# A change to a kernel

A Trainium2 kernel in raw Bass. Each change is traced through the code before it is run; then its result is given, and at the end why.

## The inputs

From the reference program:

~~~python
kernel_name = 'mk_flamingo_gated_d1_seqx_r4_4e4fe0'
~~~

The reference program's inputs, by name, type and shape:

~~~text
x: float32 [2, 1024, 256]
ctx_768: float32 [2, 64, 192]
g_xattn: float32 [1]
g_ffn: float32 [1]
L0_xattn_g_x: float32 [256]
L0_xattn_b_x: float32 [256]
L0_xattn_g_c: float32 [192]
L0_xattn_b_c: float32 [192]
L0_xattn_Wq: float32 [256, 1024]
L0_xattn_Wk: float32 [192, 1024]
L0_xattn_Wv: float32 [192, 1024]
L0_xattn_Wo: float32 [1024, 256]
L0_ffn_router_w: float32 [256, 8]
L0_ffn_router_b: float32 [8]
L0_ffn_w1: float32 [8, 256, 512]
L0_ffn_b1: float32 [8, 512]
L0_ffn_w2: float32 [8, 512, 256]
L0_ffn_b2: float32 [8, 256]
L0_ffn_sw1: float32 [2, 256, 512]
L0_ffn_sb1: float32 [2, 512]
L0_ffn_sw2: float32 [2, 512, 256]
L0_ffn_sb2: float32 [2, 256]
~~~

## The kernel

This version passes the check below. Parts that the changes do not touch are left out, as marked.

~~~python
import numpy as np
import concourse.bass as bass
from concourse import mybir
from contextlib import ExitStack
F32 = mybir.dt.float32
# ... lines 6 to 11 stand in the diff
P = 128
BATCH, SEQ, D = 2, 1024, 256
TOK = BATCH * SEQ
NT = TOK // P
TPB = SEQ // P
KD = D // P
# ... lines 18 to 21 left out
E, S, HID = 8, 2, 512
HC = HID // P
SHC = S * HC
TOPK = 2
SLOT_TILES = TOK * TOPK // P + E - 1
SLOTS = SLOT_TILES * P
SUB = 256
TPS = SUB // P
NSUB = TOK // SUB
EARLY = 6
PAIRS = SHC // 2
# ... lines 33 to 35 left out
SCALE = 1.0 / np.sqrt(DH)
BIAS_ROWS = E + S
GROUPS = ((0, 4), (4, 8), (8, NT))
# ... lines 39 to 42 left out
NAME_TILES = (E - 1) * NT + SLOT_TILES
NAME = 3
IN_FLIGHT = 4
COPIES = 3
GAP = 32
def build(nc, x, ctx, g_xattn, g_ffn, g_x, b_x, g_c, b_c, Wq, Wk, Wv, Wo,
          router_w, router_b, w1, b1, w2, b2, sw1, sb1, sw2, sb2, out):
    st = ExitStack()
    with st:
        def sb(name, shape, dt=F32):
            return st.enter_context(nc.sbuf_tensor(name, shape, dt))
        def sem(name):
            return st.enter_context(nc.semaphore(name))
        psum = st.enter_context(nc.psum_tensor("psum", [P, 8 * BANK], F32))
        bank = [psum[:, i * BANK:(i + 1) * BANK] for i in range(8)]
        y_rows = nc.dram_tensor("y_rows", [TOK, D], F32, kind="Internal").ap()
        names = nc.dram_tensor("names", [NAME_TILES * P, NAME], F32, kind="Internal").ap()
        y_tok = nc.dram_tensor("y_tok", [TOPK * TOK + NAME_TILES * P, D], F32, kind="Internal").ap()
        HT_WORDS, W_WORDS, SW_WORDS = SHC * SUB, E * HC * D, S * KD * HID
        AT_X = 0
        AT_COLS = AT_X + NT * D
        AT_Y = AT_COLS + 2 * KD * SUB
        AT_YT = AT_Y + 2 * KC * INNER
        AT_W = AT_YT + KD * TOK
        AT_SW = AT_W + 2 * W_WORDS
        AT_STEP = AT_SW + 4 * SW_WORDS
        AT_W2 = AT_STEP + 2 * SUB * 2 + 2 * HT_WORDS
        END = AT_W2 + W_WORDS
        AT_W2_HI = AT_YT + EARLY * KD * SUB - W_WORDS
# ... lines 72 to 75 left out
        def at_words(name, shape, word, dt=F32):
            return nc.alloc_sbuf_tensor_at(name, shape, dt, offset=origin + 4 * word)
        def split(name, shape, hi_word, lo_word):
            return (at_words(name + "_hi", shape, hi_word, F32R), at_words(name + "_lo", shape, lo_word, F32R))
        xs_all = at_words("xs_all", [P, NT, D], AT_X)
        no_names = at_words("no_names", [P, NAME_TILES, NAME], AT_COLS)
        assert NAME_TILES * NAME <= 2 * KD * SUB
        yT = at_words("yT", [P, NT, KD, P], AT_YT)
        A_WORDS = BATCH * KD * HJ
        A = split("A", [P, BATCH, KD, HJ], AT_W, AT_W + A_WORDS)
        VW = split("VW", [P, BATCH, NPAIR, D], AT_W + 2 * A_WORDS, AT_W + 3 * A_WORDS)
        w1_raw = at_words("w1_raw", [P, E, KD, HID], AT_W)
        w1_s = split("w1", [P, E, KD, HID], AT_W + W_WORDS, AT_W)
        w2_raw = at_words("w2_raw", [P, E, HC, D], AT_W2)
        w2_s = split("w2", [P, E, HC, D], AT_W2_HI, AT_W2)
        sw_raw = at_words("sw_raw", [P, 2 * SW_WORDS], AT_SW + 2 * SW_WORDS)
# ... lines 92 to 94 left out
        wk_sb = at_words("wk_sb", [P, KC, INNER], AT_Y)
        wv_sb = at_words("wv_sb", [P, KC, INNER], AT_Y + KC * INNER)
        wq_sb = at_words("wq_sb", [P, KD, INNER], AT_YT)
        wo_sb = at_words("wo_sb", [P, NPAIR, D], AT_YT + KD * INNER)
        def row_of(word, specs):
# ... lines 100 to 106 stand in the diff
            ("ctx_sb", [P, CDIM], F32), ("cn", [P, CDIM], F32), ("cnT", [P, KC, P], F32),
            ("kbd", [P, NPAIR, BATCH, P], F32), ("wqT", [P, NPAIR, KD, P], F32)])
        assert end <= AT_W + 4 * A_WORDS
        (Eb0, Eb1, half_sum, zbuf, xn_raw, xn_hi, xn_lo, pt_hi, pt_lo, ybuf, yTb, vbd), scratch = row_of(AT_STEP, [
            ("Eb0", [P, H, CTX], F32), ("Eb1", [P, H, CTX], F32), ("half_sum", [P, H, CTX // 2], F32),
            ("zbuf", [P, 2, D], F32), ("xn_raw", [P, 2, KD, P], F32), ("xn_hi", [P, 2, KD, P], F32R),
# ... lines 113 to 118 stand in the diff
         iota_e, iota_tile, iota_slot, oh, chosen, run_a0, run_a1, run_b0, run_b1, run_e0, run_e1, full_tile, tiles_e,  tot, place, picked, pos_f, passed,
         emap_f, first_row, unused, moved, moved_f, val, idx, prob, dif, ex, den, mv1, ve1, ra, rq, rb, r1, mx, sm, rinv, lg, v8, i8), end = row_of(scratch, [
             ("vec_rows", [NVEC, P], F32), ("cvec_rows", [NCVEC, CK], F32),
             ("b2_rows", [COPIES * GAP, D], F32),
             ("st1", [P, NT, 6], F32), ("ones", [P, P], F32),
             ("before", [P, P], F32),
             ("iota_e_i", [P, E], I32), ("iota_tile_i", [P, NT], I32), ("iota_slot_i", [P, SLOT_TILES], I32),
             ("iota_e", [P, E], F32), ("iota_tile", [P, NT], F32), ("iota_slot", [P, SLOT_TILES], F32),
# ... lines 127 to 132 left out
             ("pos_f", [P, TOPK, NT], F32), ("passed", [P, SLOT_TILES, E - 1], F32), ("emap_f", [P, SLOT_TILES], F32), ("first_row", [P, E], F32), ("unused", [P, E], F32),
             ("moved", [P, SLOT_TILES, E - 1], F32), ("moved_f", [P, SLOT_TILES], F32),
# ... lines 135 to 139 left out
        assert AT_W2 <= scratch and end <= END, (scratch, end, END)
        run_t, run_e = ((run_a0, run_a1), (run_b0, run_b1)), (run_e0, run_e1)
        ohp = picked
        def shared_buffers(name, cols_at, stage_at):
            return (split(name + "_cols", [P, TPS, KD, P], cols_at, cols_at + KD * SUB),
                    at_words(name + "_stage", [P, 2, 2, SUB], stage_at),
                    split(name + "_hT", [P, SHC, SUB], stage_at + 4 * SUB, stage_at + 4 * SUB + HT_WORDS))
        early = shared_buffers("early", AT_COLS, AT_STEP)
        SUB_WORDS = 2 * KD * SUB + 4 * SUB + 2 * HT_WORDS
        late = shared_buffers("late", AT_W + W_WORDS, AT_W + W_WORDS + 2 * KD * SUB)
        final = shared_buffers("final", AT_W + W_WORDS + SUB_WORDS, AT_W2)
# ... lines 151 to 158 stand in the diff
        assert 2 * D == PAIR_WORDS and 2 * KD * P == PAIR_WORDS and HID + HC * P == 4 * SUB
        assert end <= AT_W2
        ident = sb("ident", [P, P])
# ... lines 162 to 165 left out
        b1_col = vec_col[:, NVEC - E * HC:]
        b1_cur = sb("b1_cur", [P, 2, HC])
        rw_sb = sb("rw_sb", [P, KD, E])
        rb_bc = sb("rb_bc", [P, E])
        bias_rows = sb("bias_rows", [COPIES * GAP, D], F32R)
# ... lines 171 to 185 left out
        ld_ctx, ld_cvec, ld_k, ld_v, ld_o, ld_small, ld_gate, ld_b2 = (
            sem(n) for n in ("ld_ctx", "ld_cvec", "ld_k", "ld_v", "ld_o", "ld_small", "ld_gate", "ld_b2"))
        NX, NQ = 4, 2
        ld_q = [sem(f"ld_q{i}") for i in range(NQ)]
        ld_x = [sem(f"ld_x{i}") for i in range(NX)]
        ld_sw, ld_w1, ld_w2 = (sem(n) for n in ("ld_sw", "ld_w1", "ld_w2"))
        consts, consts_a, counters, zeros_ready, names_filled, rows_zeroed, b2_hi, b2_ready = (
            sem(n) for n in ("consts", "consts_a", "counters", "zeros_ready", "names_filled", "rows_zeroed", "b2_hi",
                             "b2_ready"))
        cst_ready, cmv_ready, cve_ready, crc_ready, cn_ready, cnt_psum, cnt_ready = (
            sem(n) for n in ("cst_ready", "cmv_ready", "cve_ready", "crc_ready", "cn_ready", "cnt_psum", "cnt_ready"))
        kv_zeroed, cvec_psum, cvec_ready, vec_psum, vec_ready, kv_psum, kv_ready, wqt_psum, wqt_ready = (
            sem(n) for n in ("kv_zeroed", "cvec_psum", "cvec_ready", "vec_psum", "vec_ready", "kv_psum", "kv_ready",
                             "wqt_psum", "wqt_ready"))
        wqt_act = sem("wqt_act")
        fold_psum, fold_hi, fold_lo, vw_psum, vw_hi, vw_lo = (
            sem(n) for n in ("fold_psum", "fold_hi", "fold_lo", "vw_psum", "vw_hi", "vw_lo"))
        st1_ready, mv1_ready, r1_step, r1_ready, tg_ready, htg_ready = (
            sem(n) for n in ("st1_ready", "mv1_ready", "r1_step", "r1_ready", "tg_ready", "htg_ready"))
        z_ready, zt_psum, xn_raw_ready, xn_hi_ready, xn_ready, s_psum, max_ready, sub_ready, exp_ready = (
            sem(n) for n in ("z_ready", "zt_psum", "xn_raw_ready", "xn_hi_ready", "xn_ready", "s_psum", "max_ready",
                             "sub_ready", "exp_ready"))
        half_ready, sum_ready, rcp_ready, p_ready, pt_psum, pt_hi_ready, pt_lo_ready, o_psum = (
            sem(n) for n in ("half_ready", "sum_ready", "rcp_ready", "p_ready", "pt_psum", "pt_hi_ready", "pt_lo_ready",
                             "o_psum"))
        x1_ready, st2_ready, mv2_ready, ve2_ready, r2_ready, y_ready = (
            sem(n) for n in ("x1_ready", "st2_ready", "mv2_ready", "ve2_ready", "r2_ready", "y_ready"))
        y_kept = [sem(f"y_kept{i}") for i in range(2)]
        yt_psum, yt_ready, l_psum, l_ready, val_ready, idx_ready, top_kept = (
            sem(n) for n in ("yt_psum", "yt_ready", "l_psum", "l_ready", "val_ready", "idx_ready", "top_kept"))
        sw_hi_ready, sw_ready, w1_hi_ready, w1_ready, w2_hi_ready, w2_ready = (
            sem(n) for n in ("sw_hi_ready", "sw_ready", "w1_hi_ready", "w1_ready", "w2_hi_ready", "w2_ready"))
# ... lines 218 to 224 stand in the diff
        names_ready, weights_kept, scattered = sem("names_ready"), sem("weights_kept"), sem("scattered")
        pair_summed, summed = sem("pair_summed"), sem("summed")
        table_loaded = [sem(f"table_loaded{i}") for i in range(IN_FLIGHT)]
        got = [sem(f"got{i}") for i in range(NT // GROUP_OUT)]
        xsl_loaded = [sem(f"xsl_loaded{i}") for i in range(2)]
        xt_psum, xt_hi, xt_lo, b1_ready, h_psum, h_ready, ht_psum, ht_raw, ht_hi, ht_lo, ye_psum, ye_ready = (
            sem(n) for n in ("xt_psum", "xt_hi", "xt_lo", "b1_ready", "h_psum", "h_ready", "ht_psum", "ht_raw", "ht_hi",
                             "ht_lo", "ye_psum", "ye_ready"))
        y_stored = [sem(f"y_stored{i}") for i in range(2)]
        bias_psum = sem("bias_psum")
        out_ready, out_stored = sem("out_ready"), sem("out_stored")
        x_rows = x.rearrange("b (t p) d -> p (b t) d", p=P)
        out_rows = out.rearrange("b (t p) d -> p (b t) d", p=P)
        y_row_tiles = y_rows.rearrange("(t p) d -> t p d", p=P)
        name_tiles = names.rearrange("(s p) c -> s p c", p=P)
        y_tiles = [y_tok[i * TOK:(i + 1) * TOK, :].rearrange("(t p) d -> p t d", p=P) for i in range(TOPK)]
# ... lines 241 to 243 left out
        def peeled(t):
            return isinstance(t, int)
# ... lines 246 to 257 left out
        def attention(eng, step, before={}):
# ... lines 259 to 293 left out
        def routed(eng, step, before={}):
# ... lines 295 to 305 left out
        ACC, LAST_ACC = 6, 2
# ... lines 307 to 310 left out
        def tiles_before(s, par):
            return (s // 2) * 16 if peeled(s) else (s - par) * 8
        @block.sync
        def _(sp):
# ... lines 315 to 335 left out
                sp.dma_start(b2_rows[n * GAP:n * GAP + E, :], b2).then_inc(ld_b2, 16)
                sp.dma_start(b2_rows[n * GAP + E:n * GAP + BIAS_ROWS, :], sb2).then_inc(ld_b2, 16)
# ... lines 338 to 345 stand in the diff
            sp.dma_start(w1_raw[:, :, :, :], w1.rearrange("e (k p) n -> p e k n", p=P)).then_inc(ld_w1, 16)
            for t in range(NT - 4, NT):
                keep_y(t)
            sp.wait_ge(routed_all, 1)
            sp.wait_ge(pos_ready, TOPK * len(RANKED))
            sp.wait_ge(names_filled, 16)
# ... lines 352 to 357 stand in the diff
                    sp.wait_ge(xt_psum, s - IN_FLIGHT + 1)
                sp.load(regs[n], name_tile[0:1, s:s + 1])
# ... lines 360 to 365 stand in the diff
            for g in GROUPS_OUT:
                for i in range(TOPK):
                    sp.dma_start(y_got[i][:, group(g), :], y_tiles[i][:, group(g), :]).then_inc(got[g], 16)
            def store_late(c):
                for t in range(c * TPS, (c + 1) * TPS):
                    sp.wait_ge(out_ready, t - EARLY * TPS + 1)
                    sp.dma_start(out_rows[:, t, :], xs_all[:, t, :]).then_inc(out_stored, 16)
            for n, g in enumerate(GROUPS_OUT[1:]):
                sp.wait_ge(summed, n + 2)
                sp.dma_start(out_rows[:, group(g), :], xs_all[:, group(g), :]).then_inc(out_stored, 16)
                if n == 0:
                    store_late(EARLY)
            store_late(LAST)
            sp.wait_ge(out_stored, 16 * (len(GROUPS_OUT) - 1 + NT - EARLY * TPS))
        @block.gpsimd
        def _(pool):
# ... lines 382 to 396 left out
            nc.gpsimd.iota(iota_slot_i[:, :], [[1, SLOT_TILES]], base=0, channel_multiplier=0).then_inc(counters, 1)
# ... lines 398 to 407 left out
            def twice_first(n_group):
                first, end = GROUPS[n_group]
                g, n = slice(first, end), n_group * 6
                pool.wait_ge(mv1_ready, end)
# ... lines 412 to 416 left out
            def twice_last(n_group):
                first, end = GROUPS[n_group]
# ... lines 419 to 476 left out
            cols_h, cols_l = early[0]
# ... lines 478 to 482 left out
            def name(first, end):
                for n, k, t in turns[first:end]:
# ... lines 485 to 493 left out
                pool.wait_ge(sh_hi, 2 + (n - NAMED_FIRST) // NAMED_PACE)
                name(n, n + NAMED_PACE)
# ... lines 496 to 502 stand in the diff
            def scatter(s):
                pool.wait_ge(ye_ready, s + 1)
                nc.gpsimd.indirect_dma_start(y_tok, bass.IndirectOffsetOnAxis(ap=table[:, s, 1:2].bitcast(I32), axis=0),
                                             ysl[:, s % 2, :], None).then_inc(y_stored[s % 2], 16)
# ... lines 507 to 513 stand in the diff
                if s + 2 < SLOT_TILES:
                    gather(s + 2)
                if s >= 3:
                    scatter(s - 3)
            for s in range(SLOT_TILES - 3, SLOT_TILES):
                scatter(s)
        @block.scalar
        def _(act):
# ... lines 522 to 526 left out
            for v, n in ((sb1.rearrange("s (m p) -> (s m) p", p=P), SHC), (g_x.rearrange("(k p) -> k p", p=P), KD),
                         (b_x.rearrange("(k p) -> k p", p=P), KD), (b1.rearrange("e (m p) -> (e m) p", p=P), E * HC)):
# ... lines 529 to 532 left out
            nc.scalar.activation(cvec_col[:, :], bank[0][0:CK, 2 * P:2 * P + NCVEC], ACT.Copy).then_inc(cvec_ready, 1)
            act.wait_ge(cvec_ready, 1)
            for k in range(KC):
                nc.scalar.activation(cnT[0:CK, k, :], bank[0][0:CK, k * P:(k + 1) * P], ACT.Identity,
                                     bias=bc_col[:, k:k + 1], scale=gc_col[:, k:k + 1]).then_inc(cnt_ready, 1)
            def blocks(dst, n, src, scale):
# ... lines 539 to 541 left out
                for a in range(2):
                    rows = slice(a * DH, (a + 1) * DH)
                    nc.scalar.activation(dst[rows, g * 4:(g + 1) * 4, :, a * CTX:(a + 1) * CTX], src[rows],
                                         ACT.Copy, scale=float(scale)).then_inc(kv_ready, 1)
# ... lines 546 to 554 left out
            nc.scalar.activation(vec_col[:, :], bank[VEC_BANK][:, 0:NVEC], ACT.Copy).then_inc(vec_ready, 1)
# ... lines 556 to 567 left out
            def values_out(pieces):
                for n in pieces:
                    b, c = VW_ORDER[n]
                    act.wait_ge(vw_psum, n + 1)
                    nc.scalar.activation(VW[0][:, b, c:c + 2, :],
                                         bank[VW_BANKS[n]].rearrange("p (c n) -> p c n", c=2),
                                         ACT.Copy).then_inc(vw_hi, 1)
# ... lines 575 to 577 left out
            def step(i, par, has, fixed):
# ... lines 579 to 595 left out
                if has(i + 3):
# ... lines 597 to 599 left out
                    for k in range(KD):
                        last = nc.scalar.activation(xn_raw[:, q, k, :], bank[0][:, k * P:(k + 1) * P], ACT.Identity,
                                                    bias=bx_col[:, k:k + 1], scale=gx_col[:, k:k + 1])
                    last.then_inc(xn_raw_ready, 1)
                    act.wait_ge(xn_raw_ready, i + 4)
                    nc.scalar.activation(xn_hi[:, q, :, :], xn_raw[:, q, :, :], ACT.Copy).then_inc(xn_hi_ready, 1)
                if has(i - 3):
                    act.wait_ge(idx_ready, i - 2)
                    nc.scalar.activation(val[:, at(i - 3), :].rearrange("p a k -> p (a k)"), v8[:, q, 0:TOPK], ACT.Copy
                                         ).then_inc(top_kept, 1)
                    nc.scalar.activation(idx[:, at(i - 3), :].rearrange("p a k -> p (a k)"), i8[:, q, 0:TOPK], ACT.Copy
                                         ).then_inc(top_kept, 1)
                if fixed == NT - 1:
                    shared(0, early, range(0, 1))
                if has(i - 1):
                    act.wait_ge(yt_psum, i)
                    if fixed is None or i >= 3:
                        act.wait_ge(l_psum, i - 2)
                    src = bank[7][:, 0:D].rearrange("p (k n) -> p k n", k=KD)
# ... lines 619 to 624 stand in the diff
                    nc.scalar.activation(sw_s[0][:, piece], sw_raw[:, piece], ACT.Copy).then_inc(sw_hi_ready, 1)
            def columns(c, buffers):
                nc.scalar.activation(buffers[0][0][:, :, :, :], yT[:, bass.ds(c * TPS, TPS), :, :], ACT.Copy
                                     ).then_inc(cols_hi, 1)
            def w1_copy(e):
                if e == 0:
                    act.wait_ge(ld_w1, 16)
                nc.scalar.activation(w1_s[0][:, e, :, :], w1_raw[:, e, :, :], ACT.Copy).then_inc(w1_hi_ready, 1)
            W2_FREE = {1: 0, 2: 0, 3: 0, 4: 0, 5: 2, 6: 4, 7: 6, 0: 6}
            def w2_copy(e):
# ... lines 635 to 638 left out
                nc.scalar.activation(w2_s[0][:, e, :, :], w2_raw[:, e, :, :], ACT.Copy).then_inc(w2_hi_ready, 1)
            def shared(c, buffers, pairs=range(PAIRS), copies=(), ahead=None):
                _, stage, (hT_h, _) = buffers
                for j in pairs:
                    act.wait_ge(sh_psum, c * PAIRS + (j + 1))
                    if j == PAIRS - 1 and ahead:
                        ahead()
                    if not (peeled(c) and (c in (0, LAST) and j < 2)):
                        act.wait_ge(sh_lo, c * PAIRS + (j - 1))
                    for u in range(2):
                        last = nc.scalar.activation(stage[:, j % 2, u, :], bank[2 + j][:, u * SUB:(u + 1) * SUB], ACT.Gelu,
                                                    bias=sb1_col[:, 2 * j + u:2 * j + u + 1])
                    last.then_inc(sh_raw, 1)
                    act.wait_ge(sh_raw, c * PAIRS + (j + 1))
                    nc.scalar.activation(hT_h[:, 2 * j:2 * j + 2, :], stage[:, j % 2, :, :], ACT.Copy).then_inc(sh_hi, 1)
# ... lines 654 to 666 left out
            def first_columns():
                act.wait_ge(yt_ready, TPS)
                act.wait_ge(names_filled, 16)
                columns(0, early)
            attention(act, step, {-3: fold_all_out, -2: values_blocks,
                                  NT - 3: exponent_and_columns, NT - 1: warm_gelu,
                                  NT: lambda: shared(0, early, range(1, 2)),
                                  NT + 1: lambda: shared(0, early, range(2, PAIRS))})
            act.wait_ge(yt_ready, NT)
            columns(1, early)
# ... lines 677 to 682 left out
            for c in range(1, EARLY):
                shared(c, early, copies=copies(c), ahead=(lambda: columns(c + 1, early)) if c + 1 < EARLY else None)
# ... lines 685 to 691 stand in the diff
                if not peeled(s) or s >= 2:
                    act.wait_ge(y_stored[par], tiles_before(s, par))
                nc.scalar.activation(ysl[:, par, :], bank[6 + par][:, 0:D], ACT.Identity,
                                     scale=table[:, at(s), 2:3].rearrange("p a c -> p (a c)")).then_inc(ye_ready, 1)
            def step(s, par, u):
                if not peeled(s) or s + 1 < SLOT_TILES:
                    turned(s + 1, 1 - par)
                else:
                    act.wait_ge(h_psum, SLOT_TILES)
                    columns(EARLY, late)
                if not peeled(s) or s >= 2:
# ... lines 703 to 705 left out
                if not peeled(s) or s >= 1:
                    act.wait_ge(ht_lo, s)
                for m in range(HC):
                    last = nc.scalar.activation(hr[:, m, :], bank[4 + par][:, m * P:(m + 1) * P], ACT.Gelu,
                                                bias=b1_cur[:, par, m:m + 1])
# ... lines 711 to 717 stand in the diff
            columns(LAST, final)
            output(SLOT_TILES - 1, (SLOT_TILES - 1) % 2)
            shared(EARLY, late)
            shared(LAST, final)
        @block.tensor
        def _(pe):
            pe.wait_ge(consts, 2)
            def warm(times):
                for n in range(times):
                    nc.tensor.transpose(bank[VEC_BANK][:, 0:P], ident[:, :], ident[:, :])
            warm(WARM)
            def context():
                pe.wait_ge(ld_cvec, 32)
                nc.tensor.transpose(bank[0][0:CK, 2 * P:2 * P + NCVEC], cvec_rows[:, :], ident[0:NCVEC, 0:NCVEC]
                                    ).then_inc(cvec_psum, 1)
                pe.wait_ge(cn_ready, 1)
                for k in range(KC):
                    last = nc.tensor.transpose(bank[0][0:CK, k * P:(k + 1) * P], cn[:, k * CK:(k + 1) * CK], ident[:, :])
# ... lines 736 to 758 left out
            nc.tensor.transpose(bank[VEC_BANK][:, 0:NVEC], vec_rows[:, :], ident[0:NVEC, 0:NVEC]).then_inc(vec_psum, 1)
# ... lines 760 to 798 left out
            def step(i, par, has, fixed):
# ... lines 800 to 876 left out
                if has(i - 1):
                    pe.wait_ge(y_ready, i)
# ... lines 879 to 883 left out
            def hidden(c, buffers, pairs=range(PAIRS)):
                (cols_h, cols_l), _, _ = buffers
                pe.wait_ge(cols_ready, c + 1)
                for j in pairs:
                    if not peeled(c) or c >= 1:
                        pe.wait_ge(sh_raw, (c - 1) * PAIRS + (j + 1))
                    for u in range(2):
                        s, hc = (2 * j + u) // HC, (2 * j + u) % HC
# ... lines 892 to 899 left out
            def bias_columns(c, steps=1):
                pe.wait_ge(comb_ready, turn_of(c) + 1)
                for n in range(steps):
                    for t in range(TPS):
                        last = nc.tensor.transpose(bank[0][0:COPIES * GAP, n * SUB + t * P:n * SUB + (t + 1) * P],
                                                   comb_cur[:, n, t, :], ident[:, :])
                last.then_inc(ct_psum, 1)
            def later_biases(c):
                pe.wait_ge(cur_ready, turn_of(c) + 1)
                for t in range(TPS):
# ... lines 910 to 916 stand in the diff
                        for m in (2 * j, 2 * j + 1):
                            for w_part in w_parts:
                                last = nc.tensor.matmul(bank[acc + t][:, 0:D], h_part[:, m, t * P:(t + 1) * P],
                                                        w_part[:, m, :],
                                                        start=start and m == 2 * j and w_part is w_parts[0],
                                                        stop=stop and m == 2 * j + 1)
                        if stop:
                            last.then_inc(acc_psum, 1)
                    return last
                turn, slot = bias or (c, 0)
                if acc == ACC:
                    pe.wait_ge(acc_free, c * TPS + TPS)
# ... lines 929 to 936 stand in the diff
                            nc.tensor.matmul(bank[acc + t][:, 0:D], bias_w[:, slot, t * P:(t + 1) * P], bias_rows[:, :],
                                             start=False, stop=False)
                        if with_later:
                            later_biases(c)
# ... lines 941 to 948 stand in the diff
                fold(0)
                fold(1)
# ... lines 951 to 959 left out
            def hidden_first(n):
                pe.wait_ge(rank_read, 1)
                pe.wait_ge(sw_ready, SW_PIECES)
                hidden(0, early, FIRST_PAIRS[n])
            attention(pe, step, {-3: fold_all, -2: value_heads, -1: values,
                                 LOOP1 + 2: first_counts,
                                 **{NT - 1 + n: lambda n=n: hidden_first(n) for n in range(len(FIRST_PAIRS))}})
            project(0, early, with_bias=False)
# ... lines 968 to 989 stand in the diff
                    pe.wait_ge(ye_ready, s - 1)
                n, e = 0, expert(u)
                for h_part, w_part in ((hr_hi, w2_s[0]), (hr_hi, w2_s[1]), (hr_lo, w2_s[0])):
                    for m in range(HC):
                        last = nc.tensor.matmul(bank[6 + par][:, 0:D], h_part[:, par, m, :],
                                                w_part[:, at(e), m, :].rearrange("p e n -> p (e n)"),
                                                start=(n == 0), stop=(n == 3 * HC - 1))
                        n += 1
                last.then_inc(ye_psum, 1)
            def step(s, par, u):
                pe.wait_ge(xt_lo, s + 1)
                if not peeled(s) or s >= 2:
                    pe.wait_ge(h_ready, s - 1)
                n, e = 0, expert(u)
                for x_part, w_part in ((xsT_hi, w1_s[0]), (xsT_hi, w1_s[1]), (xsT_lo, w1_s[0])):
# ... lines 1005 to 1007 left out
                                                start=(n == 0), stop=(n == 3 * KD - 1))
                        n += 1
# ... lines 1010 to 1016 stand in the diff
                        pe.wait_ge(acc_free, EARLY * TPS + 2)
                    give(s - 2, par, u - 2)
                pe.wait_ge(h_ready, s + 1)
                if not peeled(s) or s >= 2:
                    pe.wait_ge(ht_raw, s - 1)
                for m in range(HC):
                    last = nc.tensor.transpose(bank[4 + par][:, m * P:(m + 1) * P], hs[:, m * P:(m + 1) * P], ident[:, :])
# ... lines 1024 to 1030 stand in the diff
            give(SLOT_TILES - 2, SLOT_TILES % 2, SLOT_TILES - 2)
            hidden(EARLY, late, range(0, 1))
            give(SLOT_TILES - 1, (SLOT_TILES - 1) % 2, SLOT_TILES - 1)
            hidden(EARLY, late, range(1, PAIRS))
            bias_columns(EARLY, 2)
            hidden(LAST, final)
            pe.wait_ge(ye_ready, SLOT_TILES)
            project(EARLY, late)
            pe.wait_ge(sh_raw, LAST * PAIRS + TPS)
            project(LAST, final, acc=LAST_ACC, bias=(EARLY, 1))
        @block.vector
        def _(dve):
# ... lines 1043 to 1052 left out
            def rank_tables():
                for r in (*run_t[0], *run_t[1], *run_e):
                    nc.vector.memset(r[:, :, :] if len(r.shape) == 3 else r[:, :], 0.0).then_inc(tables_ready, 1)
# ... lines 1056 to 1060 left out
                nc.vector.tensor_scalar(first_row[:, :], iota_e[:, :], float(TOK), None, ALU.mult).then_inc(tables_ready, 1)
# ... lines 1062 to 1106 left out
            def step(i, par, has, fixed):
# ... lines 1108 to 1139 left out
                if fixed == NT - 2:
                    read_counts(0, bank[2][:, 0:COUNTS], bank[2][:, COUNTS:2 * COUNTS])
                if fixed == -1:
# ... lines 1143 to 1149 left out
                if fixed == -1:
                    values_rest(range(VW_FIRST, len(VW_ORDER)))
                    dve.wait_ge(tg_ready, 1)
                if has(i - 1):
# ... lines 1154 to 1160 stand in the diff
                if has(i + 2):
                    alone()
# ... lines 1163 to 1165 left out
                if has(i - 2):
                    if fixed is None or i >= 4:
# ... lines 1168 to 1173 left out
                if has(i + 2):
                    dve.wait_ge(max_ready, i + 3)
                    if fixed is None or i >= 0:
# ... lines 1177 to 1195 left out
            def hidden_rest(c, j, buffers):
                _, stage, (hT_h, hT_l) = buffers
                dve.wait_ge(sh_hi, c * PAIRS + (j + 1))
                pair = slice(2 * j, 2 * j + 2)
                nc.vector.tensor_tensor(hT_l[:, pair, :], stage[:, j % 2, :, :], hT_h[:, pair, :].bitcast(F32),
                                        ALU.subtract).then_inc(sh_lo, 1)
# ... lines 1202 to 1339 left out
            def hidden_rests(c, buffers, with_later=False, rests=(), ahead=None):
                for j in range(PAIRS):
# ... lines 1342 to 1344 left out
                    if j == PAIRS - 2 and ahead:
                        columns_rest(ahead, buffers)
                    if j < len(rests):
                        rests[j]()
                if with_later:
# ... lines 1350 to 1357 left out
            hidden_rests(SPLIT, early, rests=rests(SPLIT), ahead=SPLIT + 1)
            for c in range(DELAY, DELAY + len(LATER)):
                bias_weights(c, c - DELAY)
                add_step(c - 1)
                hidden_rests(c, early, with_later=True, rests=rests(c), ahead=c + 1)
            bias_weights(EARLY - 1)
# ... lines 1364 to 1372 stand in the diff
                nc.vector.tensor_tensor(hr_lo[:, par, :, :], hr[:, :, :], hr_hi[:, par, :, :].bitcast(F32), ALU.subtract
                                        ).then_inc(ht_lo, 1)
            def step(s, par, u):
                if not peeled(s) or s >= 2:
                    dve.wait_ge(ht_raw, s - 1)
                nc.vector.tensor_copy(b1_cur[:, par, :], b1_col[:, bass.ds(expert(u) * HC, HC)]).then_inc(b1_ready, 1)
                dve.wait_ge(h_psum, s + 1)
                nc.vector.tensor_copy(hs[:, :], bank[2 + par][:, :]).then_inc(h_ready, 1)
                if not peeled(s) or s + 1 < SLOT_TILES:
                    fetch(s + 1, u + 1)
# ... lines 1383 to 1393 stand in the diff
            hidden_left(SLOT_TILES - 1, (SLOT_TILES - 1) % 2)
            def add_got(n):
# ... lines 1396 to 1402 left out
            def add_last(c, acc):
                for t in range(TPS):
                    dve.wait_ge(acc_psum, c * TPS + (t + 1))
                    nc.vector.scalar_tensor_tensor(xs_all[:, c * TPS + t, :], bank[acc + t][:, 0:D], half_tg[:, 0:1],
                                                   xs_all[:, c * TPS + t, :], ALU.mult, ALU.add).then_inc(out_ready, 1)
            columns_rest(LAST, final)
            hidden_rests(EARLY, late)
# ... lines 1410 to 1434 left out
~~~

## The check

Each version is built for the chip and then run in the instruction-level simulator with its race detector on. The run must end, and the outputs must be finite and agree with the reference within bounds. A version can fail by a data race, a semaphore race, a deadlock, NaN or inf, wrong values, a read of memory that it has not written, or a refusal by the build. The simulator fills memory that was never written with NaN and refuses most reads of bytes that still belong to an earlier tile. The race detector takes semaphore waits and drains, with what follows from them, as order. Queue order serves between TensorE's matmuls and transposes, except in the row-tile case below; on another engine it does not order a compute instruction's write after an earlier compute instruction's read, whatever the distance. It also counts as data races, when nothing orders them, two engines on one PSUM bank and 32-partition quadrant, reads included; two matmuls from different row tiles of one tiling mode into one bank and quadrant; and two Pool instructions in which different Q7 cores both read or both write the same 16 partitions, the cores being counted from each operand's start partition. A wait on an engine's compute instruction covers its earlier compute instructions. Most reads of SBUF or PSUM bytes last written under another tensor's name are refused, padding included.

## Change 1, to the kernel above

~~~diff
--- before.py
+++ after.py
@@ -6,6 +6,7 @@
 F32R = mybir.dt.float32r
 I32 = mybir.dt.int32
 U32 = mybir.dt.uint32
+U16 = mybir.dt.uint16
 ALU = mybir.AluOpType
 ACT = mybir.ActivationFunctionType
 AX = mybir.AxisListType
@@ -100,7 +101,7 @@
             got = []
             for name, shape, dt in specs:
                 got.append(at_words(name, shape, word, dt))
-                word += int(np.prod(shape[1:]))
+                word += int(np.prod(shape[1:])) // (2 if dt == U16 else 1)
                 word = -(-word // 8) * 8
             return got, word
         (ctx_sb, cn, cnT, kbd, wqT), end = row_of(AT_W + 2 * A_WORDS, [
@@ -113,6 +114,7 @@
             ("xn_lo", [P, 2, KD, P], F32R), ("pt_hi", [P, NPAIR, P], F32R), ("pt_lo", [P, NPAIR, P], F32R),
             ("ybuf", [P, 2, D], F32), ("yTb", [P, 2, KD, P], F32), ("vbd", [P, NPAIR, BATCH, P], F32)])
         Eb = (Eb0, Eb1)
+        y_planes = at_words("y_planes", [P, 2, D], AT_Y)
         NVEC, NCVEC = SHC + 2 * KD + E * HC, 2 * KC
         PADT, PADE = RANK_TILES // 2, E // 2
         (vec_rows, cvec_rows, b2_rows, st1, ones, before, iota_e_i, iota_tile_i, iota_slot_i,
@@ -151,8 +153,8 @@
         y_got = [at_words(f"y_got{i}", [P, NT, D], AT_W + i * NT * D) for i in range(2)]
         assert 2 * NT * D <= W_WORDS and SUB_WORDS + 2 * KD * SUB <= W_WORDS
         assert 4 * SUB + 2 * HT_WORDS <= W_WORDS
-        (hs, hr, xsl, xsT_hi, xsT_lo, ysl, hr_hi, hr_lo), end = row_of(AT_STEP, [
-            ("hs", [P, HID], F32), ("hr", [P, HC, P], F32), ("xsl", [P, 2, D], F32),
+        (hs, hr, xsl, xsT_planes, xsT, xsT_hi, xsT_lo, ysl, hr_hi, hr_lo), end = row_of(AT_STEP, [
+            ("hs", [P, HID], F32), ("hr", [P, HC, P], F32), ("xsl", [P, 2, D], F32), ("xsT_planes", [P, 2, KD, P], U16), ("xsT", [P, KD, P], F32),
             ("xsT_hi", [P, KD, P], F32R), ("xsT_lo", [P, KD, P], F32R), ("ysl", [P, 2, D], F32),
             ("hr_hi", [P, 2, HC, P], F32R), ("hr_lo", [P, 2, HC, P], F32R)])
         PAIR_WORDS = 2 * SUB
@@ -218,7 +220,8 @@
         tables_ready, rank_read, runs_ready = sem("tables_ready"), sem("rank_read"), sem("runs_ready")
         route, chosen_ready, count_psum, dif_ready, ex_ready, pos_ready, routed_all = (
             sem(n) for n in ("route", "chosen_ready", "count_psum", "dif_ready", "ex_ready", "pos_ready", "routed_all"))
-        first_pair_used = sem("first_pair_used")
+        pairs_used, y_split = sem("pairs_used"), sem("y_split")
+        xsl_turned = [sem(f"xsl_turned{i}") for i in range(2)]
         cols_hi, cols_ready, comb_ready, ct_psum, bias_hi, cur_ready, sh_psum, sh_raw, sh_hi, sh_lo, acc_psum, acc_free = (
             sem(n) for n in ("cols_hi", "cols_ready", "comb_ready", "ct_psum", "bias_hi", "cur_ready", "sh_psum", "sh_raw",
                              "sh_hi", "sh_lo", "acc_psum", "acc_free"))
@@ -338,8 +341,8 @@
             sp.wait_ge(zeros_ready, 3)
             sp.dma_start(names.rearrange("(p j) c -> p j c", p=P), no_names[:, :, :]).then_inc(names_filled, 16)
             def keep_y(t):
-                sp.wait_ge(y_ready, t + 1)
-                sp.dma_start(y_row_tiles[t], ybuf[:, t % 2, :]).then_inc(y_kept[t % 2], 16)
+                sp.wait_ge(y_split, t + 1)
+                sp.dma_start(y_row_tiles[t], y_planes[:, t % 2, :]).then_inc(y_kept[t % 2], 16)
             for t in range(NT - 4):
                 keep_y(t)
             sp.wait_ge(s_psum, NT)
@@ -352,6 +355,15 @@
             sp.dma_start(w2_raw[:, :, :, :], w2.rearrange("e (m p) n -> p e m n", p=P)).then_inc(ld_w2, 16)
             sp.wait_ge(scattered, 16 * TOPK * NT)
             regs = [sp.alloc_register(f"names{n}") for n in range(IN_FLIGHT)]
+            def turn(s):
+                if s == 0:
+                    sp.wait_ge(pairs_used, 2)
+                    sp.wait_ge(sh_lo, (EARLY - 1) * PAIRS + 2)
+                sp.wait_ge(xsl_loaded[s % 2], 16 * (s // 2 + 1))
+                if s >= 1:
+                    sp.wait_ge(xt_psum, s)
+                sp.dma_start_transpose(xsT_planes[:, :, :, :].rearrange("p h k n -> p (h k) n"),
+                                       xsl[:, s % 2, :].bitcast(U16)).then_inc(xsl_turned[s % 2], 16)
             for s in range(SLOT_TILES):
                 n = s % IN_FLIGHT
                 if s >= IN_FLIGHT:
@@ -360,6 +372,10 @@
                 row = sp.snap(regs[n], min_val=0, max_val=NAME_TILES - 1)
                 sp.dma_start(table[:, s, :], name_tiles[at(row)].rearrange("a p c -> p (a c)")
                              ).then_inc(table_loaded[n], 16)
+                if s >= IN_FLIGHT - 1:
+                    turn(s - (IN_FLIGHT - 1))
+            for s in range(SLOT_TILES - (IN_FLIGHT - 1), SLOT_TILES):
+                turn(s)
             sp.wait_ge(ye_psum, SLOT_TILES)
             sp.wait_ge(y_stored[0], 16 * ((SLOT_TILES + 1) // 2))
             sp.wait_ge(y_stored[1], 16 * (SLOT_TILES // 2))
@@ -496,7 +512,7 @@
             def gather(s):
                 pool.wait_ge(table_loaded[s % IN_FLIGHT], 16 * (s // IN_FLIGHT + 1))
                 if s >= 2:
-                    pool.wait_ge(xt_psum, s - 1)
+                    pool.wait_ge(xsl_turned[s % 2], 16 * (s // 2))
                 nc.gpsimd.indirect_dma_start(xsl[:, s % 2, :], None, y_rows,
                                              bass.IndirectOffsetOnAxis(ap=table[:, s, 0:1].bitcast(I32), axis=0)
                                              ).then_inc(xsl_loaded[s % 2], 16)
@@ -507,7 +523,7 @@
             for kept in y_kept:
                 pool.wait_ge(kept, 16 * NT // 2)
             pool.wait_ge(sh_lo, (EARLY - 1) * PAIRS + 1)
-            pool.wait_ge(first_pair_used, 1)
+            pool.wait_ge(pairs_used, 1)
             gather(0)
             gather(1)
             for s in range(SLOT_TILES):
@@ -619,6 +635,11 @@
                     nc.scalar.activation(yTb[:, q, :, :], src, ACT.Copy)
                     nc.scalar.activation(yT[:, at(i - 1), :, :].rearrange("p a k n -> p (a k) n"), src, ACT.Copy
                                          ).then_inc(yt_ready, 1)
+                    if fixed is None or i >= 3:
+                        act.wait_ge(y_kept[q], tiles_before(i - 1, q))
+                    nc.scalar.activation(y_planes[:, q, :].bitcast(U16).rearrange("p (h d) -> p h d", h=2),
+                                         ybuf[:, q, :].bitcast(U16).rearrange("p (d h) -> p h d", h=2), ACT.Copy
+                                         ).then_inc(y_split, 1)
                 if fixed is None:
                     act.wait_ge(ld_sw, 32)
                     piece = bass.ds((i - LOOP0) * SW_PIECE, SW_PIECE)
@@ -685,7 +706,9 @@
             w2_copy(0)
             def turned(s, par):
                 act.wait_ge(xt_psum, s + 1)
-                nc.scalar.activation(xsT_hi[:, :, :], bank[par][:, 0:D].rearrange("p (k n) -> p k n", k=KD), ACT.Copy
+                if not peeled(s) or s >= 1:
+                    act.wait_ge(h_psum, s)
+                nc.scalar.activation(xsT_hi[:, :, :], xsT[:, :, :], ACT.Copy
                                      ).then_inc(xt_hi, 1)
             def output(s, par):
                 act.wait_ge(ye_psum, s + 1)
@@ -711,7 +734,8 @@
                 last.then_inc(ht_raw, 1)
                 act.wait_ge(ht_raw, s + 1)
                 nc.scalar.activation(hr_hi[:, par, :, :], hr[:, :, :], ACT.Copy).then_inc(ht_hi, 1)
-            act.wait_ge(sh_lo, (EARLY - 1) * PAIRS + 2)
+            act.wait_ge(sh_lo, (EARLY - 1) * PAIRS + 3)
+            act.wait_ge(pairs_used, 3)
             turned(0, 0)
             routed(act, step)
             output(SLOT_TILES - 2, SLOT_TILES % 2)
@@ -910,7 +934,7 @@
                     last = nc.tensor.matmul(bank[1][:, t * D:(t + 1) * D], bias_w[:, 1, t * P:(t + 1) * P],
                                             bias_rows[:, :], start=True, stop=True)
                 last.then_inc(bias_psum, 1)
-            def project(c, buffers, with_bias=True, with_later=False, middle=None, acc=ACC, bias=None):
+            def project(c, buffers, with_bias=True, with_later=False, signal=False, acc=ACC, bias=None):
                 _, _, (hT_h, hT_l) = buffers
                 def products(j, h_part, w_parts, start=False, stop=False):
                     for t in range(TPS):
@@ -929,8 +953,8 @@
                 for j in range(PAIRS):
                     pe.wait_ge(sh_hi, c * PAIRS + (j + 1))
                     used = products(j, hT_h, sw2_s, start=(j == 0))
-                    if j == 0 and middle:
-                        used.then_inc(first_pair_used, 1)
+                    if j < 3 and signal:
+                        used.then_inc(pairs_used, 1)
                     if j == 1 and with_bias:
                         pe.wait_ge(cur_ready, turn_of(turn) + 1)
                         for t in range(TPS):
@@ -941,8 +965,6 @@
                     if j >= 1:
                         pe.wait_ge(sh_lo, c * PAIRS + j)
                         products(j - 1, hT_l, sw2_s[0:1])
-                if middle:
-                    middle()
                 pe.wait_ge(sh_lo, c * PAIRS + PAIRS)
                 products(PAIRS - 1, hT_l, sw2_s[0:1], stop=True)
             def fold_all():
@@ -968,22 +990,15 @@
             count_choices(1, bank[0][:, 0:COUNTS], bank[1][:, 0:COUNTS])
             hidden(1, early)
             project(1, early, with_bias=False)
-            def shared_step(c, buffers, with_later=False, middle=None):
+            def shared_step(c, buffers, with_later=False, signal=False):
                 hidden(c, buffers, HALVES[0])
                 bias_columns(c, 2 if with_later else 1)
                 hidden(c, buffers, HALVES[1])
-                project(c, buffers, with_later=with_later, middle=middle)
+                project(c, buffers, with_later=with_later, signal=signal)
             pe.wait_ge(b2_ready, 1)
             shared_step(SPLIT, early)
             with pe.Fori(DELAY, DELAY + len(LATER)) as c:
                 shared_step(c, early, with_later=True)
-            def turn(s, par):
-                pe.wait_ge(xsl_loaded[par], tiles_before(s, par) + 16)
-                if not peeled(s) or s >= 2:
-                    pe.wait_ge(xt_lo, s - 1)
-                for k in range(KD):
-                    last = nc.tensor.transpose(bank[par][:, k * P:(k + 1) * P], xsl[:, par, k * P:(k + 1) * P], ident[:, :])
-                last.then_inc(xt_psum, 1)
             def give(s, par, u):
                 pe.wait_ge(ht_lo, s + 1)
                 if not peeled(s) or s >= 2:
@@ -1010,7 +1025,6 @@
                 last.then_inc(h_psum, 1)
                 if not peeled(s) or s + 1 < SLOT_TILES:
                     fetch(s + 1, u + 1)
-                    turn(s + 1, 1 - par)
                 if not peeled(s) or s >= 2:
                     if peeled(s) and s == 2:
                         pe.wait_ge(w2_ready, E)
@@ -1024,7 +1038,7 @@
                 last.then_inc(ht_psum, 1)
             expert, fetch = experts(pe)
             fetch(0, 0)
-            shared_step(EARLY - 1, early, middle=lambda: turn(0, 0))
+            shared_step(EARLY - 1, early, signal=True)
             pe.wait_ge(w1_ready, E)
             pe.wait_ge(sh_raw, EARLY * PAIRS)
             routed(pe, step)
@@ -1154,7 +1168,7 @@
                     dve.wait_ge(r2_ready, i)
                     if fixed is None or i >= 3:
                         dve.wait_ge(yt_psum, i - 2)
-                        dve.wait_ge(y_kept[q], tiles_before(i - 1, q))
+                        dve.wait_ge(y_split, i - 2)
                     row = xs_all[:, at(i - 1), :].rearrange("p a d -> p (a d)")
                     nc.vector.tensor_scalar(ybuf[:, q, :], row, mv2[:, q, 0:1], r2[:, q:q + 1], ALU.subtract, ALU.mult
                                             ).then_inc(y_ready, 1)
@@ -1364,9 +1378,13 @@
             add_step(EARLY - 2)
             hidden_rests(EARLY - 1, early, rests=rests(EARLY - 1))
             bias_weights(EARLY, LAST)
+            def words(s, par):
+                dve.wait_ge(xsl_turned[par], tiles_before(s, par) + 16)
+                nc.vector.tensor_copy(xsT[:, :, :].rearrange("p k n -> p (k n)").bitcast(U16).rearrange("p (k n h) -> p h k n", k=KD, h=2), xsT_planes[:, :, :, :]
+                                      ).then_inc(xt_psum, 1)
             def turned(s, par):
                 dve.wait_ge(xt_hi, s + 1)
-                nc.vector.tensor_tensor(xsT_lo[:, :, :], bank[par][:, 0:D].rearrange("p (k n) -> p k n", k=KD),
+                nc.vector.tensor_tensor(xsT_lo[:, :, :], xsT[:, :, :],
                                         xsT_hi[:, :, :].bitcast(F32), ALU.subtract).then_inc(xt_lo, 1)
             def hidden_left(s, par):
                 dve.wait_ge(ht_hi, s + 1)
@@ -1383,11 +1401,15 @@
                     turned(s + 1, 1 - par)
                 if not peeled(s) or s >= 1:
                     hidden_left(s - 1, 1 - par)
+                if not peeled(s) or s + 2 < SLOT_TILES:
+                    words(s + 2, par)
                 if peeled(s) and s + 1 == SLOT_TILES:
                     columns_rest(EARLY, late)
             expert, fetch = experts(dve)
             fetch(0, 0)
+            words(0, 0)
             turned(0, 0)
+            words(1, 1)
             w2_rest(7)
             add_step(EARLY - 1)
             routed(dve, step, {1: lambda: w2_rest(0)})
~~~

### Trace

1. The diff, in order.
- Adds `U16`; `row_of` counts a U16 tensor at half the words.
- `y_planes` [P, 2, D] is placed at `AT_Y`.
- The `AT_STEP` row gains `xsT_planes` (U16) and `xsT` (fp32).
- Semaphores: `first_pair_used` becomes `pairs_used`; `y_split` and `xsl_turned[2]` are new.
- SP: `keep_y` stores `y_planes` after `y_split`. `turn(s)` issues a DMA transpose of `xsl` into `xsT_planes`.
- Pool: `gather` waits for `xsl_turned`, and the start waits for `pairs_used`.
- ACT: splits `ybuf` into low and high halves; `turned` reads `xsT`.
- PE: `turn` and `middle` are removed; `project` signals `pairs_used` for j < 3.
- DVE: `ybuf` reuse waits for `y_split`. `words` interleaves the planes into `xsT` and increments `xt_psum`; `turned` reads `xsT`. The prologue and step gain `words` calls.

2. Does the row fit? In words: hs 512, hr 512, xsl 512, xsT_planes 256, xsT 256, xsT_hi 256, xsT_lo 256, ysl 512, hr_hi 1024, hr_lo 1024, in all 5120. `AT_W2 - AT_STEP` is 1024 + 2·2048 = 5120. `assert end <= AT_W2` holds with equality (20480 bytes on both sides), and every size is a multiple of 8 words.

3. What lies under the new places? Early stage takes words 0–1024, hT_hi 1024–3072 (512 per pair), hT_lo 3072–5120. So xsl is on pair 0, xsT_planes and xsT on pair 1, xsT_hi and xsT_lo on pair 2, ysl on pair 3.
- Pool waits `pairs_used` 1 and `sh_lo` 21.
- `turn(0)` waits 2 and 22.
- ACT waits 3 and 23.

Each wait covers both the PE and the DVE reader of its pair. `words(0)` inherits SP's waits through `xsl_turned`. ysl is written after `ye_psum`, behind all of the last early `project`. These overlays are ordered.

4. Is the layout right? ACT writes half h of value d at u16 index h·256 + d. A uint16 integer survives fp32, so the copy is exact. The transpose gives plane j = 2h + k, partition p, the half of feature k·128 + p. The output view in `words`, `(k n h) -> h k n`, puts half 0 at the lower address of each word. The values reassemble. The transpose has a 2-byte dtype, an SBUF destination and an SP issuer, as the Trainium skill's DMA page requires; that page names bf16 and fp16 and does not settle uint16. The printed lines show no refusal.

5. Is `y_planes` ordered in the attention loop? For tile 2 (i=3), ACT waits `y_kept[0]` ≥ 16, which is tile 0's store. For tile 15 it waits `y_kept[1]` ≥ 112, seven stores. SP stores tile t after `y_split` ≥ t+1. DVE rewrites `ybuf` for tile i-1 after `y_split` ≥ i-2, which covers ACT's read of tile i-3. ACT's data is ready because `yt_psum` ≥ i follows PE's `y_ready` wait. Each `y_kept` has one store in flight, so no count mixes.

6. Does the end of the store race with `w2_s[0]`, which `AT_W2_HI` may place over `AT_Y`? The pool waits for both full `y_kept` counts, but that is late for ACT's `w2_copy`. The body of `w2_copy` and much of DVE's shared code are left out, so whether a wait there covers stores 14 and 15 cannot be decided. It carries no weight here.

7. Can the new chain deadlock? SP iteration 3 issues turn(0), after gather(0). gather(2) needs `xsl_turned[0]` ≥ 16, so it follows. SP iteration s ≥ 4 waits `xt_psum` ≥ s-3, met by words(s-4), whose turn was issued one iteration earlier. PE needs `xt_lo` 1, from DVE's `turned(0)`, which waits `xt_hi` 1 from ACT's `turned(0)`, which needs `xt_psum` 1 from `words(0)`. DVE reaches that after the last early `hidden_rests`. No cycle appears.

8. Who reads and writes the single-buffered `xsT`? The writer is DVE `words`. Readers are ACT's `nc.scalar.activation(xsT_hi[:, :, :], xsT[:, :, :]` and DVE's `nc.vector.tensor_tensor(xsT_lo[:, :, :], xsT[:, :, :]`. ACT's read of tile s is closed: DVE's `turned` waits `xt_hi` ≥ s+1 before the next `words`.

9. Is DVE's own read closed? The prologue on DVE is `words(0, 0)`, `turned(0, 0)`, `words(1, 1)`. `turned(0)` reads `xsT` and increments `xt_lo` to 1. `words(1)` then writes all of `xsT`, after `dve.wait_ge(xsl_turned[par], tiles_before(s, par) + 16)`, here `xsl_turned[1]` ≥ 16. That increment comes from SP's turn(1), which waits `xsl_loaded[1]` ≥ 16 and `xt_psum` ≥ 1. `xt_psum` 1 is `words(0)`, which precedes the read. gather(1) waits `table_loaded`, `pairs_used` and `sh_lo`, none later than the read. So turn(1) may complete while `turned(0)` has not finished, and no wait on `xt_lo` lies in the chain. Only the DVE queue separates the read from the overwrite, and the check does not accept that on this engine.

10. Does the steady state add an order? At step 4, DVE runs `turned(5)` (waits `xt_hi` 6, sets `xt_lo` 6), then `hidden_left(3)` (waits `ht_hi` 4, set by ACT in step 3), then `words(6)` (waits `xsl_turned[0]` ≥ 64). turn(6) needs `xt_psum` 6, which is words(5), issued in step 3, and gather(6), which needs `xsl_turned[0]` 48. None of these follows `xt_lo` 6. PE's step 5 is what waits on it, and DVE hears of that only in its next `h_psum` wait. The last trip, words(SLOT_TILES-1) after `turned(SLOT_TILES-2)`, is alike. Existing code guards the parallel case: before rewriting `hr`, ACT waits `ht_lo` ≥ s.

11. Other reuses. `xsT_planes`: turn(s) waits `xt_psum` ≥ s, so words(s-1) has read it. `xsT_hi` and `xsT_lo`: ACT's `h_psum` ≥ s covers PE's reads, and DVE's write follows `xt_hi`. The removed PE wait on `xsl_loaded` has its counterpart in SP's `turn`. Nothing replaces an `xt_lo` wait for `xsT`.

12. Weighing. Layout, space and the pair overlays hold. The unordered pair is DVE `turned(0)` reading `xsT` against DVE `words(1)` writing it. It is present on every schedule and is first met right after the first tile's split. Acceptance of the transpose operands is a lesser doubt. The forecast is a data race on `xsT`.

Verdict before the run: it fails with a data race (chance of passing: 7 in 100).

### Result

The version produced NaN or inf.

~~~text
NonfiniteError: y_planes_86 has 69 nan elements, 0.2105712890625%
~~~

## Trying a fix

The message names y_planes and 69 nan elements. Its 0.2105712890625% is 69 of 32768, the P·D = 128·256 words of one slot, which `keep_y` stores as F32. ACT packs `ybuf` there as uint16 halves, all low halves first, so a word of the first 128 columns joins two unrelated low halves. The upper one supplies the exponent bits; these are all ones about once in 256, so about 64 of 16384 words read as NaN, near 69. The bytes are right and the change's F32 declaration of `y_planes` is at fault. The stored copy, `y_rows`, and its gathered copy, `xsl`, have the same slip. The whole path needs an integer dtype; changing only the first would move the NaN on or make a cast. Steps 9 and 10 also found the `xsT` overwrite, which needs a wait on `xt_lo`.

~~~diff
--- before.py
+++ after.py
@@ -57,5 +57,5 @@
         psum = st.enter_context(nc.psum_tensor("psum", [P, 8 * BANK], F32))
         bank = [psum[:, i * BANK:(i + 1) * BANK] for i in range(8)]
-        y_rows = nc.dram_tensor("y_rows", [TOK, D], F32, kind="Internal").ap()
+        y_rows = nc.dram_tensor("y_rows", [TOK, D], I32, kind="Internal").ap()
         names = nc.dram_tensor("names", [NAME_TILES * P, NAME], F32, kind="Internal").ap()
         y_tok = nc.dram_tensor("y_tok", [TOPK * TOK + NAME_TILES * P, D], F32, kind="Internal").ap()
@@ -115,5 +115,5 @@
             ("ybuf", [P, 2, D], F32), ("yTb", [P, 2, KD, P], F32), ("vbd", [P, NPAIR, BATCH, P], F32)])
         Eb = (Eb0, Eb1)
-        y_planes = at_words("y_planes", [P, 2, D], AT_Y)
+        y_planes = at_words("y_planes", [P, 2, D], AT_Y, I32)
         NVEC, NCVEC = SHC + 2 * KD + E * HC, 2 * KC
         PADT, PADE = RANK_TILES // 2, E // 2
@@ -155,5 +155,5 @@
         assert 4 * SUB + 2 * HT_WORDS <= W_WORDS
         (hs, hr, xsl, xsT_planes, xsT, xsT_hi, xsT_lo, ysl, hr_hi, hr_lo), end = row_of(AT_STEP, [
-            ("hs", [P, HID], F32), ("hr", [P, HC, P], F32), ("xsl", [P, 2, D], F32), ("xsT_planes", [P, 2, KD, P], U16), ("xsT", [P, KD, P], F32),
+            ("hs", [P, HID], F32), ("hr", [P, HC, P], F32), ("xsl", [P, 2, D], I32), ("xsT_planes", [P, 2, KD, P], U16), ("xsT", [P, KD, P], F32),
             ("xsT_hi", [P, KD, P], F32R), ("xsT_lo", [P, KD, P], F32R), ("ysl", [P, 2, D], F32),
             ("hr_hi", [P, 2, HC, P], F32R), ("hr_lo", [P, 2, HC, P], F32R)])
@@ -1381,4 +1381,6 @@
             def words(s, par):
                 dve.wait_ge(xsl_turned[par], tiles_before(s, par) + 16)
+                if not peeled(s) or s >= 1:
+                    dve.wait_ge(xt_lo, s)
                 nc.vector.tensor_copy(xsT[:, :, :].rearrange("p k n -> p (k n)").bitcast(U16).rearrange("p (k n h) -> p h k n", k=KD, h=2), xsT_planes[:, :, :, :]
                                       ).then_inc(xt_psum, 1)
~~~

Packed halves now stay integers from `y_planes` through `y_rows` and `xsl` to the uint16 transpose, with equal dtypes at both ends and unchanged sizes. `words(s)` waits for `xt_lo` s, set by `turned(s - 1)` earlier on DVE, so the overwrite is ordered and no cycle arises. Risks are a left-out use of `y_rows` as F32, the untested transpose of uint16 into a three-dimensional output, and an overlay at `AT_Y`. These leave moderate doubt. Chance of passing: 70 in 100.

The patched version passed the check.

The pass confirms integer types from `y_planes` to `xsl` and a build that accepts the uint16 transpose; the patched version was not run on a chip. For the NaN, the types now match unchanged bytes: the check is quiet and the program moves the same bits. The wait on `xt_lo` supplies the order that the check asks for on `xsT`, but no run tested it alone. By the printed lines step 6 stays open: the pass shows only that the race detector reported nothing there, not which wait gives the order.

## Why change 1 failed

The check demands finite values and judges a word, when an instruction or a DMA reads it, by the dtype of the view through which it is read, which is the declared type where the read takes no bitcast. Before the change, `keep_y` stored `ybuf` itself, so `y_rows` and `xsl` held whole fp32 values.

Only the checker objects to the packed words. The Trainium skill's DMA page describes a default DMA copy as a memcpy and a cast where the dtypes differ; here both were F32, so a chip would move the bits intact (not run).

The trace in hindsight. Step 4 stopped short. Its layout is right, and the patched version keeps it. It closed on "The values reassemble" and never asked whether the intermediate words are finite in the dtype of the views through which they are read. Two printed lines showed it: `y_planes = at_words("y_planes", [P, 2, D], AT_Y)`, where `at_words` defaults to F32, and the store that reads it without a bitcast.

Step 5 visited this store only for its ordering. Step 12 forecast the `xsT` race, though the packed words are stored in the attention loop, well before `words(1, 1)`, so the verdict named another failure than the one reported.

The race of steps 8 to 10 holds by the printed waits, but the failing run did not report it. The patched version adds `dve.wait_ge(xt_lo, s)` in `words`, which orders that read before the overwrite. The space sum of step 2 recounts correctly.

To carry over. When a change packs split 16-bit halves or other raw bits into a buffer, check the dtype of the view through which each instruction or DMA reads them (the declared dtype where there is no bitcast), because a checker that scans for NaN judges the intermediate words as well as the reassembled values.
